# A change to a kernel

A Trainium2 kernel in raw Bass. Each change is traced through the code before it is run; then its result is given, and at the end why.

## The inputs

From the reference program:

~~~python
kernel_name = 'mk_gnn_ffn_d1_gnn_r8_443c77'
~~~

The reference program's inputs, by name, type and shape:

~~~text
x: float32 [6250, 256]
src: int32 [100000]
dst: int32 [100000]
L0_gnn_W: float32 [256, 256]
L0_gnn_a_src: float32 [8, 32]
L0_gnn_a_dst: float32 [8, 32]
L0_gnn_bias: float32 [256]
L0_ffn_W1: float32 [256, 1024]
L0_ffn_b1: float32 [1024]
L0_ffn_Wg: float32 [1024, 8]
L0_ffn_bg: float32 [8]
L0_ffn_Wd: float32 [8, 1024, 256]
L0_ffn_bd: float32 [8, 256]
~~~

## The kernel

This version passes the check below. Parts that the changes do not touch are left out, as marked.

~~~python
from contextlib import ExitStack
import numpy as np
import concourse.bass as bass
# ... lines 4 to 9 stand in the diff
AX = mybir.AxisListType
P = 128
NODES, EDGES, F = 6250, 100000, 256
HEADS, CH = 8, 32
HID, EXPERTS = 1024, 8
SLOPE, EPS = 0.2, 1e-5
NODE_TILES = -(-NODES // P)
GROUP = 4
GROUPS = -(-NODE_TILES // GROUP)
TILES = GROUPS * GROUP
LAST = NODES - (NODE_TILES - 1) * P
EDGE_TILES = -(-EDGES // P)
PAIRS = EDGE_TILES + NODE_TILES - 1
BATCH = 8
# ... lines 24 to 26 left out
RING = 4
BANKS = 4
# ... lines 29 to 35 stand in the diff
SORTED = SORTED_TILES * P
SPREAD = 40.0
HUGE = 3e38
GUARD = 1e-16 * float(np.exp(-SPREAD))
class Steps:
    def __init__(self, eng, sem):
        self.eng, self.sem, self.n = eng, sem, 0
    def then(self, ins):
        self.n += 1
        ins.then_inc(self.sem, 1)
        self.eng.wait_ge(self.sem, self.n)
def build(nc, x, src, dst, W, a_src, a_dst, bias, W1, b1, Wg, bg, Wd, bd, out):
    ctx = ExitStack()
    with ctx:
        def dram(name, shape, dt=F32):
            return nc.dram_tensor(name, shape, dt, kind="Internal").ap()
        def sb(name, shape, dt=F32):
            return ctx.enter_context(nc.sbuf_tensor(name, shape, dt))
        m = Shared()
# ... lines 55 to 64 stand in the diff
        m.iota_p = sb("iota_p", [P, 1])
        m.stats = sb("stats", [P, TILES, 6])
# ... lines 67 to 96 stand in the diff
def scope(nc):
    ctx = ExitStack()
    sem = lambda name: ctx.enter_context(nc.semaphore(name))
    sb = lambda name, shape, dt=F32: ctx.enter_context(nc.sbuf_tensor(name, shape, dt))
    ps = lambda name, shape=(P, 512): ctx.enter_context(nc.psum_tensor(name, list(shape), F32))
    return ctx, sem, sb, ps
# ... lines 103 to 119 left out
    ctx, sem, sb, ps = scope(nc)
# ... lines 121 to 138 left out
        first = sb("first", [P, PAIR_COLS])
# ... lines 140 to 143 left out
        bank = [ps(f"tab{k}") for k in range(8)]
        s_fill, s_pad, s_edges, s_last = sem("fill"), sem("pads_stored"), sem("edges_stored"), sem("lasts_loaded")
# ... lines 146 to 149 left out
        block = ctx.enter_context(nc.Block())
        @block.sync
        def _(sp):
            sp.dma_start(m.src_d[0:EDGES].rearrange("(a b) -> a b", a=16), src.rearrange("(a b) -> a b", a=16)).then_inc(s_edges, 16)
            sp.dma_start(m.dst_d[0:EDGES].rearrange("(a b) -> a b", a=16), dst.rearrange("(a b) -> a b", a=16)).then_inc(s_edges, 16)
            n = (EDGE_TILES - 1) * P
            with nc.allow_non_contiguous_dma(reason="the last destination of every full edge tile"):
                sp.dma_start(last_i[0:1, :], dst[0:n].rearrange("(t e) -> t e", e=P)[:, P - 1:P].rearrange("t a -> a t")).then_inc(s_last, 16)
            sp.wait_ge(s_fill, 2)
            sp.dma_start(m.src_d[EDGES:].rearrange("(a b) -> a b", b=PADC), pad_src[:, :]).then_inc(s_pad, 16)
            sp.dma_start(m.dst_d[EDGES:].rearrange("(a b) -> a b", b=PADC), pad_dst[:, :]).then_inc(s_pad, 16)
# ... lines 161 to 227 left out
def project(nc, m, x, W, a_src, a_dst):
    ctx, sem, sb, ps = scope(nc)
    with ctx:
# ... lines 231 to 234 left out
        wt = sb("wt", [P, KF, F + 2 * HEADS])
        xn = sb("xn", [P, GROUP, F])
        xt = sb("xt", [P, GROUP, F])
# ... lines 238 to 243 left out
        low = [ps(f"pt{k}") for k in range(4)]
        high = [ps(f"pm{k}") for k in range(4)]
# ... lines 246 to 248 left out
        s_xn, s_xfree, s_t, s_xt, s_mm, s_h = sem("xn_ready"), sem("xn_free"), sem("xn_transposed"), sem("xt_ready"), sem("h_done"), sem("h_kept")
        s_rows, s_ext, s_extT, s_extd, s_extb = (sem("rows_stored"), sem("extremes_ready"), sem("extremes_turned"),
            sem("extremes_diagonal"), sem("extremes_everywhere"))
        block = ctx.enter_context(nc.Block())
        @block.sync
        def _(sp):
            sp.wait_ge(s_xz, 1)
            full = (NODE_TILES - 1)
            for t0 in range(0, full, 12):
                sp.dma_start(m.xres[:, t0:t0 + 12, :], x[t0 * P:(t0 + 12) * P, :].rearrange("(t p) c -> p t c", p=P)).then_inc(s_x, 16)
            sp.dma_start(m.xres[0:LAST, full, :], x[full * P:, :]).then_inc(s_x, 16)
            with sp.Fori(0, GROUPS) as g:
                sp.wait_ge(s_h, (g + 1) * GROUP)
                sp.dma_start(m.rows_d[bass.ds(g * GROUP * P, GROUP * P), :].rearrange("(t p) c -> p t c", p=P),
                             m.acc[:, bass.ds(g * GROUP, GROUP), :]).then_inc(s_rows, 16)
        @block.gpsimd
        def _(g):
            g.memset(m.xres[:, NODE_TILES - 1:, :], 0.0).then_inc(s_xz, 1)
# ... lines 267 to 279 left out
        def _(v):
# ... lines 281 to 286 left out
            for k in range(KF):
                for n in range(2):
                    h0 = n * HEADS + k * (P // CH)
                    last = v.tensor_scalar(a_blk[:, k, h0:h0 + P // CH], head4[:, :], a_col[:, k, n:n + 1], None, ALU.mult)
# ... lines 291 to 298 stand in the diff
            v.sem_inc(s_var, 1)
            v.wait_ge(s_sd, 1)
            chain.then(v.reciprocal(m.rstd[:, :], m.rstd[:, :]))
            with v.Fori(0, GROUPS) as g:
                for k in range(GROUP):
                    t = g * GROUP + k
                    v.tensor_scalar(xn[:, k, :], m.xres[:, bass.ds(t, 1), :].squeeze(1), m.mean[:, bass.ds(t, 1)],
                                    m.rstd[:, bass.ds(t, 1)], ALU.subtract, ALU.mult).then_inc(s_xn, 1)
                for k in range(GROUP):
                    t = g * GROUP + k
                    v.wait_ge(s_mm, t + 1)
# ... lines 310 to 316 stand in the diff
            v.wait_ge(s_extT, 1)
            chain.then(v.tensor_reduce(ext_c[:, :], low[0][0:2 * HEADS, 0:P], axis=AX.X, op=ALU.max))
            v.tensor_scalar(ext_d[:, :], m.ident[0:2 * HEADS, 0:2 * HEADS], ext_c[:, 0:1], None, ALU.mult).then_inc(s_extd, 1)
            v.wait_ge(s_extb, 1)
            chain.then(v.tensor_copy(ext_b[:, :], low[1][:, 0:2 * HEADS]))
            dst_s, shift = m.score_t[:, :, 0:HEADS], m.score_t[:, :, HEADS:]
# ... lines 323 to 355 left out
def exact_bounds(nc, m):
    ctx, sem, sb, ps = scope(nc)
    with ctx:
        best = sb("best", [P, TILES, HEADS])
        idx1 = sb("idx1", [P, 1], I32)
        row1 = sb("row1", [P, ROW])
        hot1 = sb("hot1", [P, P])
        off1 = sb("off1", [P, P])
        held = sb("held", [P, HEADS, P])
        top = sb("top", [P, HEADS])
        bank = [ps(f"held_t{k}") for k in range(2)]
        s_i, s_r, s_held, s_t, s_c, s_b = sem("pair_idx_ready"), sem("pair_rows"), sem("held_ready"), sem("held_turned"), sem("pair_step"), sem("dve_step")
        STEPS = 4
        block = ctx.enter_context(nc.Block())
# ... lines 370 to 374 left out
        def _(g):
            with when_wide(g, mybir.EngineType.Pool):
                with g.Fori(0, PAIRS) as p:
                    g.wait_ge(s_i, p + 1)
                    g.nop(nofuse=True)
                    g.indirect_dma_start(out=row1[:, :], out_offset=None, in_=m.rows_d,
                                         in_offset=bass.IndirectOffsetOnAxis(ap=idx1[:, 0:1], axis=0)).then_inc(s_r, 16)
            g.nop(nofuse=True)
        @block.vector
# ... lines 384 to 390 stand in the diff
                    v.wait_ge(s_c, p * STEPS + 1)
                    v.tensor_scalar(off1[:, :], hot1[:, :], HUGE, HUGE, ALU.mult, ALU.subtract).then_inc(s_c, 1)
# ... lines 393 to 399 stand in the diff
                        skip_runtime_bounds_check_because="counts at most 48 turns")[1][0]
                    v.wait_ge(s_t, p + 1)
# ... lines 402 to 413 left out
        def _(pe):
            with when_wide(pe, mybir.EngineType.PE):
                with pe.Fori(0, PAIRS) as p:
                    pe.wait_ge(s_held, p + 1)
                    for h in range(HEADS):
                        last = pe.transpose(bank[h // 4][:, (h % 4) * P:(h % 4 + 1) * P], held[:, h, :], m.ident[:, :])
                    last.then_inc(s_t, 1)
            pe.nop(nofuse=True)
def own_edges(nc, m):
    ctx, sem, sb, ps = scope(nc)
    with ctx:
        own = sb("own", [P, TILES, HEADS])
        rest_b = sb("rest_b", [P, TILES, 2 * HEADS])
        s_chain, s_own, s_ownx = sem("dve_step"), sem("own_ready"), sem("own_exp")
        block = ctx.enter_context(nc.Block())
# ... lines 429 to 435 stand in the diff
            rest = rest_b[:, :, :]
            chain.then(v.tensor_copy(m.score_s[:, 0, :, :], m.score_t[:, :, :]))
            chain.then(v.tensor_tensor(rest, m.score_t[:, :, :], m.score_s[:, 0, :, :], ALU.subtract))
            chain.then(v.tensor_copy(m.score_s[:, 1, :, :], rest))
# ... lines 440 to 451 stand in the diff
        idx = sb("idx", [P, RING, BATCH], I32)
        rows = sb("rows", [P, RING, BATCH, ROW])
        msg = sb("msg", [P, 2, BATCH, ROW])
        hot = sb("hot", [P, 4, BATCH, P])
        hot_t = sb("hot_t", [P, 2, BATCH, P], BF16)
        dst_z = sb("dst_z", [P, 4, BATCH, 2 * HEADS])
# ... lines 458 to 463 left out
        s_dst, s_dz, s_z, s_e, s_msg = sem("dst_scores_ready"), sem("dst_scores_kept"), sem("z_ready"), sem("exp_ready"), sem("msg_ready")
        s_sum, s_acc, s_step = sem("sums_ready"), sem("sums_added"), sem("dve_step")
        block = ctx.enter_context(nc.Block())
# ... lines 467 to 476 left out
        def _(sp):
            pass
        @block.gpsimd
        def _(g):
            def gather(b, r, n):
                h = r % RING
                g.wait_ge(s_idx, b + 1)
                g.nop(nofuse=True)
                for k in range(BATCH):
                    g.indirect_dma_start(out=rows[:, h, k, :], out_offset=None, in_=m.rows_d,
                                         in_offset=bass.IndirectOffsetOnAxis(ap=idx[:, h, k:k + 1], axis=0)).then_inc(s_rows[h], 16)
            all_batches(g, gather)
        @block.scalar
        def _(a):
# ... lines 491 to 498 left out
            def keep_scores(b, r):
                a.wait_ge(s_dst, b + 1)
# ... lines 501 to 507 stand in the diff
            a.sem_inc(s_free, RING)
# ... lines 509 to 515 left out
        def _(v):
            def make_hot(b, r, ks=(0, BATCH)):
                n = ks[1] - ks[0]
                col = m.rel_t[:, bass.ds(b * BATCH + ks[0], n)]
                v.tensor_tensor(hot[:, r % 4, ks[0]:ks[1], :], m.iota[:, 0:P].unsqueeze(1).broadcast_to([P, n, P]),
                                col.unsqueeze(2).broadcast_to([P, n, P]), ALU.is_equal).then_inc(s_hot, 1)
            def add_sum(b, k, node):
# ... lines 523 to 525 left out
                a = m.acc[:, bass.ds(node, 1), :].squeeze(1)
# ... lines 527 to 542 stand in the diff
                v.scalar_tensor_tensor(zz, zz, SLOPE, zz, ALU.mult, ALU.max).then_inc(s_step, 1)
                if not first:
                    add_sum(b - 1, 5, last4[1])
                v.wait_ge(s_step, 2 * b + 2)
                v.tensor_tensor(zz, zz, dst_z[:, r % 4, :, HEADS:], ALU.subtract).then_inc(s_z, 1)
# ... lines 548 to 612 left out
def finish_attention(nc, m, bias):
    ctx, sem, sb, ps = scope(nc)
    with ctx:
        den = sb("den", [P, TILES, HEADS])
        bias_b = sb("bias_b", [P, F])
        s_bias, s_chain, s_var, s_sd = sem("bias_loaded"), sem("dve_step"), sem("variance_ready"), sem("deviation_ready")
        block = ctx.enter_context(nc.Block())
        @block.sync
        def _(sp):
            sp.dma_start(bias_b[:, :], bias.partition_broadcast(P)).then_inc(s_bias, 16)
        @block.scalar
        def _(a):
            a.wait_ge(s_var, 1)
            a.activation(m.rstd[:, :], m.rstd[:, :], ACT.Sqrt).then_inc(s_sd, 1)
# ... lines 627 to 634 stand in the diff
            chain.then(v.tensor_tensor(m.xres[:, :, :], m.xres[:, :, :], a, ALU.add))
# ... lines 636 to 638 left out
            v.sem_inc(s_var, 1)
# ... lines 640 to 642 left out
        def _(g):
            pass
        @block.tensor
        def _(pe):
            pass
def route(nc, m, W1, b1, Wg, bg):
    ctx, sem, sb, ps = scope(nc)
    with ctx:
# ... lines 651 to 657 stand in the diff
        before = sb("before", [P, TILES, EXPERTS])
        tot = sb("tot", [P, TILES, EXPERTS])
# ... lines 660 to 662 left out
        tok_i = sb("tok_i", [P, TILES], I32)
# ... lines 664 to 668 left out
        base = sb("base", [P, EXPERTS])
# ... lines 670 to 706 stand in the diff
        def _(a):
            a.wait_ge(s_w1, 32)
            with a.Fori(0, GROUPS) as g:
                for k in range(KH):
                    a.wait_ge(s_hid, g * KH + k + 1)
                    a.activation(ht[:, k, :], hid[k % 4][:, :], ACT.Gelu, bias=m.b1c[:, k:k + 1]).then_inc(s_ht, 1)
            a.wait_ge(s_max, 1)
            a.activation(logit[:, :, :], logit[:, :, :], ACT.Exp).then_inc(s_exp, 1)
        @block.vector
        def _(v):
            chain = Steps(v, s_chain)
# ... lines 718 to 736 stand in the diff
            chain.then(v.tensor_reduce(seen[:, :], logit[:, :, :], axis=AX.X, op=ALU.max))
            wide = seen[:, :].unsqueeze(2).broadcast_to([P, TILES, EXPERTS])
            v.tensor_tensor(logit[:, :, :], logit[:, :, :], wide, ALU.subtract).then_inc(s_max, 1)
            v.wait_ge(s_exp, 1)
# ... lines 741 to 749 stand in the diff
            for e in range(EXPERTS):
# ... lines 751 to 753 left out
            v.tensor_tensor(onehot[:, :, :], onehot[:, :, :], valid[:, :].unsqueeze(2).broadcast_to([P, TILES, EXPERTS]), ALU.mult).then_inc(s_oh, 1)
# ... lines 755 to 761 stand in the diff
                v.tensor_copy(run[1 - n][:, 0:s, :], run[n][:, 0:s, :])
                chain.then(v.tensor_tensor(run[1 - n][:, s:, :], run[n][:, s:, :], run[n][:, 0:TILES - s, :], ALU.add))
                n, s = 1 - n, 2 * s
            count = run[n][:, TILES - 1, :]
# ... lines 766 to 778 left out
            chain.then(v.tensor_tensor(before[:, :, :], before[:, :, :], tot[:, :, :], ALU.subtract))
# ... lines 780 to 934 stand in the diff
    import numpy as _np
# ... lines 936 to 940 left out
    for name in _INS:
        a = _np.ascontiguousarray(inputs[name])
        arrays[f"in_{name}_dram"] = a
        args.append(nc.dram_tensor(f"in_{name}_dram", a.shape, _mybir.dt.from_np(a.dtype), kind="ExternalInput").ap())
    args.append(nc.dram_tensor("out_dram", (NODES, F), F32, kind="ExternalOutput").ap())
# ... lines 946 to 948 left out
~~~

## The check

Each version is built for the chip and then run in the instruction-level simulator with its race detector on. The run must end, and the outputs must be finite and agree with the reference within bounds. A version can fail by a data race, a semaphore race, a deadlock, NaN or inf, wrong values, a read of memory that it has not written, or a refusal by the build. The simulator fills memory that was never written with NaN and refuses most reads of bytes that still belong to an earlier tile.

## Change 1, to the kernel above

~~~diff
--- before.py
+++ after.py
@@ -4,6 +4,7 @@
 from concourse import mybir
 F32 = mybir.dt.float32
 BF16 = mybir.dt.bfloat16
+F32R = mybir.dt.float32r
 I32 = mybir.dt.int32
 ALU = mybir.AluOpType
 ACT = mybir.ActivationFunctionType
@@ -29,7 +30,11 @@
 PARTS = 3
 PAIR_COLS = -(-(BATCHES + 3) * BATCH // P)
 PAIR_PAD = PAIR_COLS * P
-ROW = F + HEADS
+ROW = HEADS + F
+PROB, TOKEN = ROW + F, ROW + F + 1
+REC = ROW + F + 2
+SREC = REC - HEADS
+PAD_TOKEN = 1 << 14
 PAD_DST = 16384
 KF, KH = F // P, HID // P
 SORTED_TILES = (NODES + EXPERTS * (P - 1)) // P
@@ -55,10 +60,7 @@
         m.rows_d = dram("rows_d", (TILES * P, ROW))
         m.src_d = dram("src_d", (PAIR_PAD * P,), I32)
         m.dst_d = dram("dst_d", (PAIR_PAD * P,), I32)
-        m.sorted_d = dram("sorted_d", (SORTED, F))
-        m.y_d = dram("y_d", (SORTED, F))
-        m.xres = sb("xres", [P, TILES, F])
-        m.acc = sb("acc", [P, TILES, ROW])
+        m.sorted_d = dram("sorted_d", (SORTED, SREC))
         m.ident = sb("ident", [P, P])
         m.ones = sb("ones", [P, P])
         m.iota = sb("iota", [P, PAIR_PAD])
@@ -67,30 +69,30 @@
         m.mean = sb("mean", [P, TILES])
         m.rstd = sb("rstd", [P, TILES])
         m.tmp = sb("tmp", [P, TILES])
-        with ExitStack() as edge:
-            def esb(name, shape, dt=F32):
-                return edge.enter_context(nc.sbuf_tensor(name, shape, dt))
-            m.idx_t = esb("idx_t", [P, PAIR_PAD], I32)
-            m.rel_t = esb("rel_t", [P, PAIR_PAD])
-            m.node_t = esb("node_t", [1, PAIR_PAD], I32)
-            m.score_t = esb("score_t", [P, TILES, 2 * HEADS])
-            m.score_s = esb("score_s", [P, PARTS, TILES, 2 * HEADS], BF16)
-            pair_tables(nc, m, src, dst)
-            m.wide = esb("wide", [1, 1], I32)
-            project(nc, m, x, W, a_src, a_dst)
-            exact_bounds(nc, m)
-            own_edges(nc, m)
-            gather_edges(nc, m)
-        finish_attention(nc, m, bias)
-        m.w1 = sb("w1", [P, KF, HID])
         m.b1c = sb("b1c", [P, KH])
-        m.prob = sb("prob", [P, TILES])
-        m.pos = sb("pos", [P, TILES], I32)
         m.eid = sb("eid", [1, SORTED_TILES], I32)
-        if DEBUG:
-            dump(nc, m, out)
-            return
-        route(nc, m, W1, b1, Wg, bg)
+        with ExitStack() as records:
+            m.big = records.enter_context(nc.sbuf_tensor("big", [P, TILES, REC], F32, side="right"))
+            m.acc = m.big[:, :, 0:ROW]
+            m.xres = m.big[:, :, ROW:ROW + F]
+            with ExitStack() as edge:
+                def esb(name, shape, dt=F32):
+                    return edge.enter_context(nc.sbuf_tensor(name, shape, dt))
+                m.idx_t = esb("idx_t", [P, PAIR_PAD], I32)
+                m.rel_t = esb("rel_t", [P, PAIR_PAD])
+                m.node_t = esb("node_t", [1, PAIR_PAD], I32)
+                m.score_t = esb("score_t", [P, TILES, 2 * HEADS])
+                m.score_s = esb("score_s", [P, PARTS, TILES, 2 * HEADS], BF16)
+                m.wide = esb("wide", [1, 1], I32)
+                pair_tables(nc, m, src, dst)
+                project(nc, m, x, W, a_src, a_dst)
+                exact_bounds(nc, m)
+                own_edges(nc, m)
+                gather_edges(nc, m)
+            finish_attention(nc, m, bias)
+            m.w1h = sb("w1h", [P, KF, HID], F32R)
+            m.w1l = sb("w1l", [P, KF, HID], F32R)
+            route(nc, m, W1, b1, Wg, bg)
         experts(nc, m, Wd, bd, out)
 class Shared:
     pass
@@ -291,8 +293,9 @@
             last.then_inc(s_blk, 1)
             v.wait_ge(s_wa, 1)
             for k in range(KF):
-                v.tensor_copy(wt[:, k, 0:F], low[k][:, 0:F])
-                last = v.tensor_copy(wt[:, k, F:], low[2 + k][:, 0:2 * HEADS])
+                v.tensor_copy(wt[:, k, HEADS:ROW], low[k][:, 0:F])
+                v.tensor_copy(wt[:, k, 0:HEADS], low[2 + k][:, 0:HEADS])
+                last = v.tensor_copy(wt[:, k, ROW:], low[2 + k][:, HEADS:2 * HEADS])
             last.then_inc(s_wtc, 1)
             v.wait_ge(s_x, 80)
             layer_stats(v, m, chain)
@@ -310,7 +313,7 @@
                     v.tensor_copy(m.acc[:, bass.ds(t, 1), :].squeeze(1), high[k][:, 0:ROW])
                     v.tensor_copy(m.score_t[:, bass.ds(t, 1), 0:HEADS].squeeze(1), high[k][:, ROW:ROW + HEADS]).then_inc(s_h, 1)
             v.wait_ge(s_h, TILES)
-            as_h = m.acc[:, :, F:ROW].rearrange("p t h -> p h t")
+            as_h = m.acc[:, :, 0:HEADS].rearrange("p t h -> p h t")
             v.tensor_reduce(ext[:, 0:HEADS], as_h, axis=AX.X, op=ALU.max)
             chain.then(v.tensor_reduce(ext[:, HEADS:], as_h, axis=AX.X, op=ALU.min))
             v.tensor_scalar(ext[:, HEADS:], ext[:, HEADS:], -1.0, None, ALU.mult).then_inc(s_ext, 1)
@@ -384,7 +387,7 @@
         def _(v):
             with when_wide(v, mybir.EngineType.DVE):
                 chain = Steps(v, s_b)
-                chain.then(v.tensor_copy(best[:, :, :], m.acc[:, :, F:ROW]))
+                chain.then(v.tensor_copy(best[:, :, :], m.acc[:, :, 0:HEADS]))
                 with v.Fori(0, PAIRS) as p:
                     v.tensor_copy(idx1[:, :], m.idx_t[:, bass.ds(p, 1)]).then_inc(s_i, 1)
                     v.tensor_scalar(hot1[:, :], m.iota[:, 0:P], m.rel_t[:, bass.ds(p, 1)], None, ALU.is_equal).then_inc(s_c, 1)
@@ -393,7 +396,7 @@
                     v.wait_ge(s_c, p * STEPS + 2)
                     v.wait_ge(s_r, 16 * p + 16)
                     for h in range(HEADS):
-                        last = v.scalar_tensor_tensor(held[:, h, :], hot1[:, :], row1[:, F + h:F + h + 1], off1[:, :], ALU.mult, ALU.add)
+                        last = v.scalar_tensor_tensor(held[:, h, :], hot1[:, :], row1[:, h:h + 1], off1[:, :], ALU.mult, ALU.add)
                     last.then_inc(s_held, 1)
                     node = nc.values_load_multi_w_load_instructions(
                         m.node_t[0:1, bass.ds(p, 1)], engines=(mybir.EngineType.DVE,), min_val=0, max_val=NODE_TILES - 1,
@@ -429,7 +432,7 @@
         @block.scalar
         def _(a):
             a.wait_ge(s_own, 1)
-            a.activation(m.acc[:, :, F:ROW], own[:, :, :], ACT.Exp).then_inc(s_ownx, 1)
+            a.activation(m.acc[:, :, 0:HEADS], own[:, :, :], ACT.Exp).then_inc(s_ownx, 1)
         @block.vector
         def _(v):
             chain = Steps(v, s_chain)
@@ -440,12 +443,12 @@
             chain.then(v.tensor_tensor(rest, rest, m.score_s[:, 1, :, :], ALU.subtract))
             chain.then(v.tensor_copy(m.score_s[:, 2, :, :], rest))
             dst_s, shift = m.score_t[:, :, 0:HEADS], m.score_t[:, :, HEADS:]
-            chain.then(v.tensor_tensor(own[:, :, :], dst_s, m.acc[:, :, F:ROW], ALU.add))
+            chain.then(v.tensor_tensor(own[:, :, :], dst_s, m.acc[:, :, 0:HEADS], ALU.add))
             chain.then(v.scalar_tensor_tensor(own[:, :, :], own[:, :, :], SLOPE, own[:, :, :], ALU.mult, ALU.max))
             v.tensor_tensor(own[:, :, :], own[:, :, :], shift, ALU.subtract).then_inc(s_own, 1)
             v.wait_ge(s_ownx, 1)
-            hh = m.acc[:, :, 0:F].rearrange("p t (h c) -> p t h c", h=HEADS)
-            chain.then(v.tensor_tensor(hh, hh, m.acc[:, :, F:ROW].unsqueeze(3).broadcast_to([P, TILES, HEADS, CH]), ALU.mult))
+            hh = m.acc[:, :, HEADS:ROW].rearrange("p t (h c) -> p t h c", h=HEADS)
+            chain.then(v.tensor_tensor(hh, hh, m.acc[:, :, 0:HEADS].unsqueeze(3).broadcast_to([P, TILES, HEADS, CH]), ALU.mult))
 def gather_edges(nc, m):
     ctx, sem, sb, ps = scope(nc)
     with ctx:
@@ -501,7 +504,7 @@
                 a.activation(dst_z[:, r % 4, :, :], dsts[:, 0:BATCH * 2 * HEADS].rearrange("p (k c) -> p k c", k=BATCH), ACT.Copy).then_inc(s_dz, 1)
             def batch(b, r, n):
                 a.wait_ge(s_z, b + 1)
-                a.activation(msg[:, r % 2, :, F:ROW], z[:, r % 2, :, :], ACT.Exp).then_inc(s_e, 1)
+                a.activation(msg[:, r % 2, :, 0:HEADS], z[:, r % 2, :, :], ACT.Exp).then_inc(s_e, 1)
                 give_idx(b + RING - 1, r + RING - 1)
                 turned(b + 2, r + 2)
                 keep_scores(b + 1, r + 1)
@@ -527,16 +530,16 @@
                 v.tensor_tensor(a, a, sums[k % BANKS][:, 0:ROW], ALU.add).then_inc(s_acc, 1)
             def messages(b, r, q):
                 h = r % 2
-                v.tensor_tensor(msg[:, h, q:q + 2, 0:F].rearrange("p k (h c) -> p k h c", h=HEADS),
-                                rows[:, r % RING, q:q + 2, 0:F].rearrange("p k (h c) -> p k h c", h=HEADS),
-                                msg[:, h, q:q + 2, F:ROW].unsqueeze(3).broadcast_to([P, 2, HEADS, CH]), ALU.mult).then_inc(s_msg, 1)
+                v.tensor_tensor(msg[:, h, q:q + 2, HEADS:ROW].rearrange("p k (h c) -> p k h c", h=HEADS),
+                                rows[:, r % RING, q:q + 2, HEADS:ROW].rearrange("p k (h c) -> p k h c", h=HEADS),
+                                msg[:, h, q:q + 2, 0:HEADS].unsqueeze(3).broadcast_to([P, 2, HEADS, CH]), ALU.mult).then_inc(s_msg, 1)
             def batch(b, r, n, first=False):
                 h = r % 2
                 zz = z[:, h, :, :]
                 last4 = None if first else node_tiles(mybir.EngineType.DVE, b * BATCH - 4, 4)
                 v.wait_ge(s_rows[r % RING], 16 * BATCH * (n + 1))
                 v.wait_ge(s_dz, b + 1)
-                v.tensor_tensor(zz, rows[:, r % RING, :, F:ROW], dst_z[:, r % 4, :, 0:HEADS], ALU.add).then_inc(s_step, 1)
+                v.tensor_tensor(zz, rows[:, r % RING, :, 0:HEADS], dst_z[:, r % 4, :, 0:HEADS], ALU.add).then_inc(s_step, 1)
                 if not first:
                     add_sum(b - 1, 4, last4[0])
                 v.wait_ge(s_step, 2 * b + 1)
@@ -627,8 +630,8 @@
         @block.vector
         def _(v):
             chain = Steps(v, s_chain)
-            a = m.acc[:, :, 0:F]
-            chain.then(v.tensor_scalar(den[:, :, :], m.acc[:, :, F:ROW], GUARD, None, ALU.add))
+            a = m.acc[:, :, HEADS:ROW]
+            chain.then(v.tensor_scalar(den[:, :, :], m.acc[:, :, 0:HEADS], GUARD, None, ALU.add))
             chain.then(v.reciprocal(den[:, :, :], den[:, :, :]))
             ah = a.rearrange("p t (h c) -> p t h c", h=HEADS)
             chain.then(v.tensor_tensor(ah, ah, den[:, :, :].unsqueeze(3).broadcast_to([P, TILES, HEADS, CH]), ALU.mult))
@@ -651,7 +654,12 @@
         wg = sb("wg", [P, KH, EXPERTS])
         bg_b = sb("bg_b", [P, EXPERTS])
         xn = sb("xn2", [P, GROUP, F])
-        xt = sb("xt2", [P, KF, GROUP * P])
+        w1 = sb("w1", [P, KF, HID])
+        xh = sb("xh2", [P, KF, GROUP * P], F32R)
+        xl = sb("xl2", [P, KF, GROUP * P], F32R)
+        gate_s = sb("gate_s", [EXPERTS, GROUP * P])
+        prob = sb("prob", [P, TILES])
+        pos = sb("pos", [P, TILES], I32)
         ht = sb("ht", [P, KH, GROUP * P])
         logit = sb("logit", [P, TILES, EXPERTS])
         onehot = sb("onehot", [P, TILES, EXPERTS])
@@ -670,37 +678,40 @@
         ends = sb("ends", [1, SORTED_TILES, EXPERTS])
         eid_f = sb("eid_f", [1, SORTED_TILES])
         pos_f = sb("pos_f", [P, TILES])
-        zeros = sb("zeros", [P, F])
+        zeros = sb("zeros", [P, SREC])
         turned = [ps(f"turned{k}") for k in range(KF)]
         hid = [ps(f"hid{k}") for k in range(4)]
         gate = ps("gate")
-        totals = ps("totals")
+        gate_t = ps("gate_t")
         s_w1, s_wg, s_zero, s_zeroed, s_tok = sem("w1_loaded"), sem("wg_loaded"), sem("zeros_made"), sem("sorted_zeroed"), sem("token_ids")
-        s_xn, s_t, s_xt, s_hid, s_ht, s_gate, s_kept = (sem("xn_ready"), sem("xn_turned"), sem("xt_ready"), sem("hidden_done"),
-            sem("gelu_done"), sem("gates_done"), sem("gates_kept"))
+        s_xn, s_t, s_xt, s_hid, s_ht, s_gate, s_kept, s_gt, s_gback = (sem("xn_ready"), sem("xn_turned"), sem("xt_ready"), sem("hidden_done"),
+            sem("gelu_done"), sem("gates_done"), sem("gates_kept"), sem("gates_out"), sem("gates_turned"))
+        s_wsplit, s_split, s_fill = sem("w1_split"), sem("high_parts"), sem("fill_number")
         s_chain, s_max, s_exp, s_oh, s_cnt, s_pos, s_scat = (sem("dve_step"), sem("max_taken"), sem("exp_done"), sem("onehot_ready"),
             sem("counted"), sem("places_ready"), sem("tokens_sorted"))
         block = ctx.enter_context(nc.Block())
         @block.sync
         def _(sp):
-            sp.dma_start(m.w1[:, :, :], W1.rearrange("(k p) c -> p k c", p=P)).then_inc(s_w1, 16)
+            sp.dma_start(w1[:, :, :], W1.rearrange("(k p) c -> p k c", p=P)).then_inc(s_w1, 16)
             with nc.allow_non_contiguous_dma(reason="a bias over the partitions"):
                 sp.dma_start(m.b1c[:, :], b1.rearrange("(k p) -> p k", p=P)).then_inc(s_w1, 16)
             sp.dma_start(wg[:, :, :], Wg.rearrange("(k p) c -> p k c", p=P)).then_inc(s_wg, 16)
             sp.dma_start(bg_b[:, :], bg.partition_broadcast(P)).then_inc(s_wg, 16)
-            sp.wait_ge(s_zero, 1)
+            sp.wait_ge(s_fill, 1)
             sp.dma_start(m.sorted_d.rearrange("(t p) c -> p t c", p=P),
-                         zeros[:, :].unsqueeze(1).broadcast_to([P, SORTED_TILES, F])).then_inc(s_zeroed, 16)
+                         zeros[:, :].unsqueeze(1).broadcast_to([P, SORTED_TILES, SREC])).then_inc(s_zeroed, 16)
         @block.gpsimd
         def _(g):
             g.memset(zeros[:, :], 0.0).then_inc(s_zero, 1)
+            g.wait_ge(s_zero, 1)
+            g.memset(zeros[:, SREC - 1:].bitcast(I32), PAD_TOKEN).then_inc(s_fill, 1)
             g.iota(tok_i[:, :], [[P, TILES]], base=0, channel_multiplier=1).then_inc(s_tok, 1)
             g.wait_ge(s_zeroed, 16)
             g.wait_ge(s_pos, 1)
             for t in range(NODE_TILES):
                 n = P if t < NODE_TILES - 1 else LAST
-                g.indirect_dma_start(out=m.sorted_d, out_offset=bass.IndirectOffsetOnAxis(ap=m.pos[0:n, t:t + 1], axis=0),
-                                     in_=m.acc[0:n, t, 0:F], in_offset=None).then_inc(s_scat, 16)
+                g.indirect_dma_start(out=m.sorted_d, out_offset=bass.IndirectOffsetOnAxis(ap=pos[0:n, t:t + 1], axis=0),
+                                     in_=m.big[0:n, t, HEADS:REC], in_offset=None).then_inc(s_scat, 16)
             g.wait_ge(s_scat, 16 * NODE_TILES)
             g.nop(nofuse=True)
         @block.scalar
@@ -718,19 +729,46 @@
             def normal(to, t):
                 return v.tensor_scalar(to, m.xres[:, bass.ds(t, 1), :].squeeze(1),
                                        m.mean[:, bass.ds(t, 1)], m.rstd[:, bass.ds(t, 1)], ALU.subtract, ALU.mult)
-            with v.Fori(0, GROUPS) as g:
-                for k in range(GROUP):
-                    t = g * GROUP + k
-                    last = normal(xn[:, k, :], t)
+            def normals(g):
+                for k in range(GROUP):
+                    last = normal(xn[:, k, :], g * GROUP + k)
                 last.then_inc(s_xn, 1)
                 for k in range(GROUP):
-                    normal(m.acc[:, bass.ds(g * GROUP + k, 1), 0:F].squeeze(1), g * GROUP + k)
+                    normal(m.acc[:, bass.ds(g * GROUP + k, 1), HEADS:ROW].squeeze(1), g * GROUP + k)
+            def split_x(g):
                 v.wait_ge(s_t, g + 1)
                 for f in range(KF):
-                    last = v.tensor_copy(xt[:, f, :], turned[f][:, :])
+                    v.tensor_copy(xh[:, f, :], turned[f][:, :]).then_inc(s_split, 1)
+                v.wait_ge(s_split, 2 * g + 4)
+                for f in range(KF):
+                    last = v.tensor_tensor(xl[:, f, :], turned[f][:, :], xh[:, f, :].bitcast(F32), ALU.subtract)
                 last.then_inc(s_xt, 1)
+            def keep_gates(g):
+                v.wait_ge(s_gback, g + 1)
+                v.tensor_copy(logit[:, bass.ds(g * GROUP, GROUP), :], gate_t[:, 0:GROUP * EXPERTS].rearrange("p (t e) -> p t e", e=EXPERTS)).then_inc(s_kept, 1)
+            def group(g, first=False, last=False):
+                if not last:
+                    normals(g + 1)
+                if not first:
+                    keep_gates(g - 1)
+                if not last:
+                    split_x(g + 1)
                 v.wait_ge(s_gate, g + 1)
-                v.tensor_copy(logit[:, bass.ds(g * GROUP, GROUP), :], gate[:, 0:GROUP * EXPERTS].rearrange("p (t e) -> p t e", e=EXPERTS)).then_inc(s_kept, 1)
+                v.tensor_copy(gate_s[:, :], gate[0:EXPERTS, :]).then_inc(s_gt, 1)
+            v.wait_ge(s_w1, 32)
+            for f in range(KF):
+                v.tensor_copy(m.w1h[:, f, :], w1[:, f, :]).then_inc(s_split, 1)
+            v.wait_ge(s_split, 2)
+            for f in range(KF):
+                last = v.tensor_tensor(m.w1l[:, f, :], w1[:, f, :], m.w1h[:, f, :].bitcast(F32), ALU.subtract)
+            last.then_inc(s_wsplit, 1)
+            normals(0)
+            split_x(0)
+            group(0, first=True)
+            with v.Fori(1, GROUPS - 1) as g:
+                group(g)
+            group(GROUPS - 1, last=True)
+            keep_gates(GROUPS - 1)
             v.wait_ge(s_kept, GROUPS)
             v.wait_ge(s_wg, 32)
             chain.then(v.tensor_tensor(logit[:, :, :], logit[:, :, :], bg_b[:, :].unsqueeze(1).broadcast_to([P, TILES, EXPERTS]), ALU.add))
@@ -741,9 +779,11 @@
             chain.then(v.tensor_reduce(seen[:, :], logit[:, :, :], axis=AX.X, op=ALU.add))
             chain.then(v.reciprocal(seen[:, :], seen[:, :]))
             chain.then(v.tensor_tensor(logit[:, :, :], logit[:, :, :], wide, ALU.mult))
-            chain.then(v.tensor_reduce(m.prob[:, :], logit[:, :, :], axis=AX.X, op=ALU.max))
-            chain.then(v.tensor_tensor(logit[:, :, :], logit[:, :, :], m.prob[:, :].unsqueeze(2).broadcast_to([P, TILES, EXPERTS]), ALU.is_ge))
+            chain.then(v.tensor_reduce(prob[:, :], logit[:, :, :], axis=AX.X, op=ALU.max))
+            chain.then(v.tensor_tensor(logit[:, :, :], logit[:, :, :], prob[:, :].unsqueeze(2).broadcast_to([P, TILES, EXPERTS]), ALU.is_ge))
             v.wait_ge(s_tok, 1)
+            v.tensor_copy(m.big[:, :, PROB:PROB + 1], prob[:, :].unsqueeze(2))
+            chain.then(v.tensor_copy(m.big[:, :, TOKEN:TOKEN + 1].bitcast(I32), tok_i[:, :].unsqueeze(2)))
             chain.then(v.tensor_copy(valid[:, :], tok_i[:, :]))
             chain.then(v.tensor_scalar(valid[:, :], valid[:, :], float(NODES), None, ALU.is_lt))
             chain.then(v.memset(seen[:, :], 0.0))
@@ -755,7 +795,7 @@
             v.wait_ge(s_cnt, 1)
             flat = lambda b: b[:, :, :].rearrange("p t e -> p (t e)")
             v.tensor_copy(flat(before), turned[0][:, 0:TILES * EXPERTS])
-            chain.then(v.tensor_copy(flat(tot), totals[:, 0:TILES * EXPERTS]))
+            chain.then(v.tensor_copy(flat(tot), turned[1][:, 0:TILES * EXPERTS]))
             chain.then(v.tensor_copy(flat(run[0]), flat(tot)))
             n, s = 0, 1
             while s < TILES:
@@ -780,155 +820,196 @@
             chain.then(v.tensor_tensor(before[:, :, :], before[:, :, :], base[:, :].unsqueeze(1).broadcast_to([P, TILES, EXPERTS]), ALU.add))
             chain.then(v.tensor_tensor(before[:, :, :], before[:, :, :], onehot[:, :, :], ALU.mult))
             chain.then(v.tensor_reduce(pos_f[:, :], before[:, :, :], axis=AX.X, op=ALU.add))
-            v.tensor_copy(m.pos[:, :], pos_f[:, :]).then_inc(s_pos, 1)
+            v.tensor_copy(pos[:, :], pos_f[:, :]).then_inc(s_pos, 1)
             chain.then(v.tensor_tensor(ends[:, :, :], m.iota[0:1, 0:SORTED_TILES].unsqueeze(2).broadcast_to([1, SORTED_TILES, EXPERTS]),
                                        cum[c][0:1, :].unsqueeze(1).broadcast_to([1, SORTED_TILES, EXPERTS]), ALU.is_ge))
             chain.then(v.tensor_reduce(eid_f[:, :], ends[:, :, :], axis=AX.X, op=ALU.add))
             chain.then(v.tensor_scalar(m.eid[:, :], eid_f[:, :], float(EXPERTS - 1), None, ALU.min))
         @block.tensor
         def _(pe):
-            pe.wait_ge(s_w1, 32)
-            pe.wait_ge(s_wg, 32)
-            pe.sem_inc(s_ht, 4)
-            with pe.Fori(0, GROUPS) as g:
+            def turn_x(g):
                 pe.wait_ge(s_xn, g + 1)
                 for k in range(GROUP):
                     for f in range(KF):
                         last = pe.transpose(turned[f][:, k * P:(k + 1) * P], xn[:, k, f * P:(f + 1) * P], m.ident[:, :])
                 last.then_inc(s_t, 1)
+            def turn_gates(g):
+                pe.wait_ge(s_gt, g + 1)
+                pe.nop(nofuse=True)
+                for k in range(GROUP):
+                    last = pe.transpose(gate_t[:, k * EXPERTS:(k + 1) * EXPERTS], gate_s[:, k * P:(k + 1) * P], m.ident[0:EXPERTS, 0:EXPERTS])
+                last.then_inc(s_gback, 1)
+            def group(g, first=False, last=False):
                 pe.wait_ge(s_xt, g + 1)
                 for k in range(KH):
                     pe.wait_ge(s_ht, g * KH + k + 1)
-                    for f in range(KF):
-                        last = pe.matmul(hid[k % 4][:, :], m.w1[:, f, k * P:(k + 1) * P], xt[:, f, :], start=(f == 0), stop=(f == KF - 1))
-                    last.then_inc(s_hid, 1)
-                pe.wait_ge(s_ht, (g + 1) * KH + 4)
-                for k in range(GROUP):
-                    for f in range(KH):
-                        last = pe.matmul(gate[:, k * EXPERTS:(k + 1) * EXPERTS], ht[:, f, k * P:(k + 1) * P], wg[:, f, :], start=(f == 0), stop=(f == KH - 1))
-                last.then_inc(s_gate, 1)
+                    hidden_chunk(pe, m, hid[k % 4], xh, xl, k).then_inc(s_hid, 1)
+                    if k == 1 and not first:
+                        turn_gates(g - 1)
+                if not last:
+                    turn_x(g + 1)
+                for f in range(KH):
+                    pe.wait_ge(s_ht, g * KH + f + 5)
+                    done = pe.matmul(gate[0:EXPERTS, :], wg[:, f, :], ht[:, f, :], start=(f == 0), stop=(f == KH - 1))
+                done.then_inc(s_gate, 1)
+            pe.wait_ge(s_wsplit, 1)
+            pe.wait_ge(s_wg, 32)
+            pe.sem_inc(s_ht, 4)
+            turn_x(0)
+            group(0, first=True)
+            with pe.Fori(1, GROUPS - 1) as g:
+                group(g)
+            group(GROUPS - 1, last=True)
+            turn_gates(GROUPS - 1)
             pe.wait_ge(s_oh, 1)
             oh = onehot[:, :, :].rearrange("p t e -> p (t e)")
             pe.matmul(turned[0][:, 0:TILES * EXPERTS], upper[:, :], oh, start=True, stop=True)
-            pe.matmul(totals[:, 0:TILES * EXPERTS], m.ones[:, :], oh, start=True, stop=True).then_inc(s_cnt, 1)
+            pe.matmul(turned[1][:, 0:TILES * EXPERTS], m.ones[:, :], oh, start=True, stop=True).then_inc(s_cnt, 1)
+def hidden_chunk(pe, m, bank, xh, xl, k):
+    passes = [(w, x, f) for f in range(KF) for w, x in ((m.w1h, xh), (m.w1h, xl), (m.w1l, xh))]
+    for n, (w, x, f) in enumerate(passes):
+        done = pe.matmul(bank[:, :], w[:, f, k * P:(k + 1) * P], x[:, f, :], start=(n == 0), stop=(n == len(passes) - 1))
+    return done
 def experts(nc, m, Wd, bd, out):
     ctx, sem, sb, ps = scope(nc)
     with ctx:
-        wd = sb("wd", [P, EXPERTS, KH, F])
-        bd_r = sb("bd_r", [1, EXPERTS, F])
-        flat, at = m.acc[:, :, :].rearrange("p t c -> p (t c)"), 0
-        views = []
-        for a, b, c in ((2, GROUP, F), (2, GROUP, F), (1, KF, GROUP * P), (1, KH, GROUP * P)):
-            views.append(flat[:, at:at + a * b * c].rearrange("p (a b c) -> p a b c", a=a, b=b))
-            at += a * b * c
-        xs, yb, xt, ht = views[0], views[1], views[2].squeeze(1), views[3].squeeze(1)
+        wdh = sb("wdh", [P, EXPERTS, KH, F], F32R)
+        wdl = sb("wdl", [P, EXPERTS, KH, F], F32R)
+        bd_b = sb("bd_b", [P, EXPERTS, F])
+        rec = sb("rec", [P, 2, GROUP, SREC])
+        wraw = rec[:, :, :, :].rearrange("p a b c -> p (a b c)")[:, 0:2 * KH * F].rearrange("p (a k c) -> p a k c", a=2, k=KH)
+        xh = sb("xh3", [P, KF, GROUP * P], F32R)
+        xl = sb("xl3", [P, KF, GROUP * P], F32R)
+        hh = sb("hh", [P, 2, GROUP * P], F32R)
+        hl = sb("hl", [P, 2, GROUP * P], F32R)
+        hf = sb("hf", [P, 2, GROUP * P])
+        res = sb("res", [P, 2, GROUP, F])
         turned = [ps(f"xturned{k}") for k in range(KF)]
-        hid = [ps(f"xhid{k}") for k in range(4)]
-        ybank = [ps(f"ybank{k}") for k in range(2)]
-        s_wd, s_bd, s_xs, s_t, s_xt = sem("wd_loaded"), sem("bd_loaded"), [sem(f"tokens_loaded{k}") for k in range(2)], sem("tokens_turned"), sem("xt_ready")
-        s_hid, s_ht, s_y, s_yk, s_ys = sem("hidden_done"), sem("gelu_done"), sem("y_done"), sem("y_kept"), [sem(f"y_stored{k}") for k in range(2)]
-        s_back, s_out, s_fin = sem("y_back"), sem("out_ready"), sem("out_stored")
+        hid = [ps(f"xhid{k}") for k in range(2)]
+        ybank = [ps(f"ybank{k}") for k in range(GROUP)]
+        s_raw, s_wh, s_wl, s_bd = [sem(f"wd_loaded{k}") for k in range(2)], sem("wd_high"), sem("wd_low"), sem("bd_loaded")
+        s_rec, s_t, s_xh, s_xt = [sem(f"tokens_loaded{k}") for k in range(2)], sem("tokens_turned"), sem("x_high"), sem("x_split")
+        s_hid, s_ht, s_hl = sem("hidden_done"), sem("gelu_done"), sem("gelu_low")
+        s_y, s_biased, s_res, s_out = sem("y_done"), sem("y_biased"), sem("result_ready"), [sem(f"results_stored{k}") for k in range(2)]
         block = ctx.enter_context(nc.Block())
         SG = SORTED_TILES // GROUP // 2
-        def rows(table, g):
-            return table[bass.ds(g * GROUP * P, GROUP * P), :].rearrange("(t p) c -> p t c", p=P)
+        def group_experts(engine, g):
+            return nc.values_load_multi_w_load_instructions(
+                m.eid[0:1, bass.ds(g * GROUP, GROUP)], engines=(engine,), min_val=0, max_val=EXPERTS - 1,
+                skip_runtime_bounds_check_because="the smaller of a count and 7")[1]
         @block.sync
         def _(sp):
-            sp.dma_start(bd_r[:, :, :], bd.unsqueeze(0)).then_inc(s_bd, 16)
-            sp.sem_inc(s_t, 2)
+            sp.dma_start(bd_b[:, :, :], bd.partition_broadcast(P)).then_inc(s_bd, 16)
+            for e in range(EXPERTS):
+                if e >= 2:
+                    sp.wait_ge(s_wl, e - 1)
+                sp.dma_start(wraw[:, e % 2, :, :], Wd[e].rearrange("(k p) c -> p k c", p=P)).then_inc(s_raw[e % 2], 16)
+            sp.wait_ge(s_wl, EXPERTS)
             for h in range(2):
-                sp.dma_start(xs[:, h, :, :], m.sorted_d[h * GROUP * P:(h + 1) * GROUP * P, :].rearrange("(t p) c -> p t c", p=P)).then_inc(s_xs[h], 16)
-            for e in range(EXPERTS):
-                sp.dma_start(wd[:, e, :, :], Wd[e].rearrange("(k p) c -> p k c", p=P)).then_inc(s_wd, 16)
+                sp.dma_start(rec[:, h, :, :], m.sorted_d[h * GROUP * P:(h + 1) * GROUP * P, :].rearrange("(t p) c -> p t c", p=P)).then_inc(s_rec[h], 16)
             with sp.Fori(1, SG) as i:
                 for h in range(2):
-                    sp.wait_ge(s_t, 2 * i + h + 1)
-                    sp.dma_start(xs[:, h, :, :], rows(m.sorted_d, 2 * i + h)).then_inc(s_xs[h], 16)
-            for g in range(GROUPS - 1):
-                sp.wait_ge(s_out, (g + 1) * GROUP)
-                sp.dma_start(out[g * GROUP * P:(g + 1) * GROUP * P, :].rearrange("(t p) c -> p t c", p=P),
-                             m.xres[:, g * GROUP:(g + 1) * GROUP, :]).then_inc(s_fin, 16)
-            sp.wait_ge(s_out, NODE_TILES)
-            sp.dma_start(out[(NODE_TILES - 1) * P:, :], m.xres[0:LAST, NODE_TILES - 1, :]).then_inc(s_fin, 16)
-            sp.wait_ge(s_fin, 16 * GROUPS)
+                    sp.wait_ge(s_out[h], 16 * GROUP * i)
+                    sp.dma_start(rec[:, h, :, :], m.sorted_d[bass.ds((2 * i + h) * GROUP * P, GROUP * P), :].rearrange("(t p) c -> p t c", p=P)).then_inc(s_rec[h], 16)
+            for h in range(2):
+                sp.wait_ge(s_out[h], 16 * GROUP * SG)
         @block.gpsimd
         def _(g):
-            for h in range(2):
-                g.wait_ge(s_ys[h], 16 * (SG + 1))
-            for t in range(NODE_TILES):
-                n = P if t < NODE_TILES - 1 else LAST
-                g.indirect_dma_start(out=m.acc[0:n, t, 0:F], out_offset=None, in_=m.y_d,
-                                     in_offset=bass.IndirectOffsetOnAxis(ap=m.pos[0:n, t:t + 1], axis=0)).then_inc(s_back, 16)
+            with g.Fori(0, SG) as i:
+                for h in range(2):
+                    for k in range(GROUP):
+                        g.wait_ge(s_res, (2 * i + h) * GROUP + k + 1 + GROUP)
+                        g.nop(nofuse=True)
+                        g.indirect_dma_start(out=out, out_offset=bass.IndirectOffsetOnAxis(ap=rec[:, h, k, SREC - 1:].bitcast(I32), axis=0),
+                                             in_=res[:, h, k, :], in_offset=None, bounds_check=NODES - 1, oob_is_err=False).then_inc(s_out[h], 16)
         @block.scalar
         def _(a):
+            for e in range(EXPERTS):
+                a.wait_ge(s_raw[e % 2], 16 * (e // 2 + 1))
+                a.activation(wdh[:, e, :, :], wraw[:, e % 2, :, :], ACT.Copy).then_inc(s_wh, 1)
             with a.Fori(0, SG) as i:
                 for h in range(2):
                     g = 2 * i + h
                     for k in range(KH):
                         a.wait_ge(s_hid, g * KH + k + 1)
-                        a.activation(ht[:, k, :], hid[k % 4][:, :], ACT.Gelu, bias=m.b1c[:, k:k + 1]).then_inc(s_ht, 1)
-                    a.wait_ge(s_yk, (g + 1) * GROUP + 2)
-                    a.dma_start(rows(m.y_d, g), yb[:, h, :, :]).then_inc(s_ys[h], 16)
+                        a.wait_ge(s_hl, g * KH + k + 1)
+                        a.activation(hh[:, k % 2, :], hid[k % 2][:, :], ACT.Gelu, bias=m.b1c[:, k:k + 1])
+                        a.activation(hf[:, k % 2, :], hid[k % 2][:, :], ACT.Gelu, bias=m.b1c[:, k:k + 1]).then_inc(s_ht, 1)
         @block.vector
         def _(v):
+            def split_x(g):
+                v.wait_ge(s_t, g + 1)
+                for f in range(KF):
+                    last = v.tensor_copy(xh[:, f, :], turned[f][:, :])
+                last.then_inc(s_xh, 1)
+                v.wait_ge(s_xh, g + 1)
+                for f in range(KF):
+                    last = v.tensor_tensor(xl[:, f, :], turned[f][:, :], xh[:, f, :].bitcast(F32), ALU.subtract)
+                last.then_inc(s_xt, 1)
+            def group(g, h, last=False):
+                expert = group_experts(mybir.EngineType.DVE, g)
+                for k in range(KH):
+                    v.wait_ge(s_ht, g * KH + k + 3)
+                    v.tensor_tensor(hl[:, k % 2, :], hf[:, k % 2, :], hh[:, k % 2, :].bitcast(F32), ALU.subtract).then_inc(s_hl, 1)
+                if not last:
+                    split_x(g + 1)
+                for k in range(GROUP):
+                    v.wait_ge(s_y, g * GROUP + k + 1)
+                    v.tensor_tensor(res[:, h, k, :], ybank[k][:, 0:F], bd_b[:, bass.ds(expert[k], 1), :].squeeze(1), ALU.add).then_inc(s_biased, 1)
+                for k in range(GROUP):
+                    v.wait_ge(s_biased, g * GROUP + k + 1)
+                    v.scalar_tensor_tensor(res[:, h, k, :], res[:, h, k, :], rec[:, h, k, 2 * F:2 * F + 1],
+                                           rec[:, h, k, F:2 * F], ALU.mult, ALU.add).then_inc(s_res, 1)
+            v.wait_ge(s_bd, 16)
+            for e in range(EXPERTS):
+                v.wait_ge(s_wh, e + 1)
+                v.tensor_tensor(wdl[:, e, :, :], wraw[:, e % 2, :, :], wdh[:, e, :, :].bitcast(F32), ALU.subtract).then_inc(s_wl, 1)
+            v.sem_inc(s_hl, 2)
+            split_x(0)
+            with v.Fori(0, SG - 1) as i:
+                for h in range(2):
+                    group(2 * i + h, h)
             for h in range(2):
-                v.sem_inc(s_ys[h], 16)
-            with v.Fori(0, SG) as i:
-                for h in range(2):
-                    g = 2 * i + h
-                    v.wait_ge(s_t, g + 3)
-                    for f in range(KF):
-                        last = v.tensor_copy(xt[:, f, :], turned[f][:, :])
-                    last.then_inc(s_xt, 1)
-                    v.wait_ge(s_ys[h], 16 * (i + 1))
-                    for k in range(GROUP):
-                        v.wait_ge(s_y, g * GROUP + k + 1)
-                        v.tensor_copy(yb[:, h, k, :], ybank[k % 2][:, 0:F]).then_inc(s_yk, 1)
-            v.wait_ge(s_back, 16 * NODE_TILES)
-            for t in range(NODE_TILES):
-                n = P if t < NODE_TILES - 1 else LAST
-                v.scalar_tensor_tensor(m.xres[0:n, t, :], m.acc[0:n, t, 0:F], m.prob[0:n, t:t + 1], m.xres[0:n, t, :], ALU.mult, ALU.add).then_inc(s_out, 1)
+                group(2 * SG - 2 + h, h, last=(h == 1))
         @block.tensor
         def _(pe):
-            pe.sem_inc(s_ht, 4)
-            pe.sem_inc(s_yk, 2)
-            pe.wait_ge(s_bd, 16)
-            pe.wait_ge(s_wd, 16 * EXPERTS)
-            with pe.Fori(0, SG) as i:
+            def turn_x(g, h, i):
+                pe.wait_ge(s_rec[h], 16 * (i + 1))
+                for k in range(GROUP):
+                    for f in range(KF):
+                        last = pe.transpose(turned[f][:, k * P:(k + 1) * P], rec[:, h, k, f * P:(f + 1) * P], m.ident[:, :])
+                last.then_inc(s_t, 1)
+            def group(g, h, i, last=False):
+                expert = group_experts(mybir.EngineType.PE, g)
+                def down(k):
+                    pe.wait_ge(s_hl, g * KH + k + 3)
+                    for t in range(GROUP):
+                        if k == 0:
+                            pe.wait_ge(s_res, g * GROUP + t + 1)
+                        y, cols = ybank[t][:, 0:F], slice(t * P, (t + 1) * P)
+                        high, low = (w[:, bass.ds(expert[t], 1), k, :].squeeze(1) for w in (wdh, wdl))
+                        pe.matmul(y, hh[:, k % 2, cols], high, start=(k == 0), stop=False)
+                        pe.matmul(y, hh[:, k % 2, cols], low, start=False, stop=False)
+                        done = pe.matmul(y, hl[:, k % 2, cols], high, start=False, stop=(k == KH - 1))
+                        if k == KH - 1:
+                            done.then_inc(s_y, 1)
+                pe.wait_ge(s_xt, g + 1)
+                for k in range(KH):
+                    pe.wait_ge(s_ht, g * KH + k + 1)
+                    hidden_chunk(pe, m, hid[k % 2], xh, xl, k).then_inc(s_hid, 1)
+                    if k > 0:
+                        down(k - 1)
+                if not last:
+                    turn_x(g + 1, 1 - h, i + h)
+                down(KH - 1)
+            pe.sem_inc(s_ht, 2)
+            pe.sem_inc(s_res, GROUP)
+            turn_x(0, 0, 0)
+            with pe.Fori(0, SG - 1) as i:
                 for h in range(2):
-                    g = 2 * i + h
-                    pe.wait_ge(s_xs[h], 16 * (i + 1))
-                    for k in range(GROUP):
-                        for f in range(KF):
-                            last = pe.transpose(turned[f][:, k * P:(k + 1) * P], xs[:, h, k, f * P:(f + 1) * P], m.ident[:, :])
-                    last.then_inc(s_t, 1)
-                    pe.wait_ge(s_xt, g + 1)
-                    for k in range(KH):
-                        pe.wait_ge(s_ht, g * KH + k + 1)
-                        for f in range(KF):
-                            last = pe.matmul(hid[k % 4][:, :], m.w1[:, f, k * P:(k + 1) * P], xt[:, f, :], start=(f == 0), stop=(f == KF - 1))
-                        last.then_inc(s_hid, 1)
-                    _, expert = nc.values_load_multi_w_load_instructions(
-                        m.eid[0:1, bass.ds(g * GROUP, GROUP)], engines=(mybir.EngineType.PE,), min_val=0, max_val=EXPERTS - 1,
-                        skip_runtime_bounds_check_because="the smaller of a count and 7")
-                    pe.wait_ge(s_ht, (g + 1) * KH + 4)
-                    for k in range(GROUP):
-                        pe.wait_ge(s_yk, g * GROUP + k + 1)
-                        for f in range(KH):
-                            pe.matmul(ybank[k % 2][:, 0:F], ht[:, f, k * P:(k + 1) * P], wd[:, bass.ds(expert[k], 1), f, :].squeeze(1), start=(f == 0), stop=False)
-                        pe.matmul(ybank[k % 2][:, 0:F], m.ones[0:1, :], bd_r[0:1, bass.ds(expert[k], 1), :].squeeze(1), start=False, stop=True).then_inc(s_y, 1)
-DEBUG = False
-def dump(nc, m, out):
-    ctx, sem, sb, ps = scope(nc)
-    with ctx:
-        s = sem("out_stored")
-        block = ctx.enter_context(nc.Block())
-        @block.sync
-        def _(sp):
-            full = NODE_TILES - 1
-            sp.dma_start(out[0:full * P, :].rearrange("(t p) c -> p t c", p=P), m.xres[:, 0:full, :]).then_inc(s, 16)
-            sp.dma_start(out[full * P:, :], m.xres[0:LAST, full, :]).then_inc(s, 16)
-            sp.wait_ge(s, 32)
+                    group(2 * i + h, h, i)
+            for h in range(2):
+                group(2 * SG - 2 + h, h, SG - 1, last=(h == 1))
 _INS = ['x', 'src', 'dst', 'L0_gnn_W', 'L0_gnn_a_src', 'L0_gnn_a_dst', 'L0_gnn_bias', 'L0_ffn_W1', 'L0_ffn_b1', 'L0_ffn_Wg',
         'L0_ffn_bg', 'L0_ffn_Wd', 'L0_ffn_bd']
 def kernel(**inputs):
~~~

### Trace

1. Hunks in order.
 - F32R is named.
 - Layout constants: ROW becomes HEADS+F = 264, PROB = 520, TOKEN = 521, REC = 522, SREC = 514.
 - `m.big` [P, 52, 522] on side "right"; `m.acc` and `m.xres` become views of it. `y_d`, `prob`, `pos` and `w1` leave the shared set; `w1h` and `w1l` join it.
 - project, exact_bounds, own_edges, gather_edges, finish_attention: scores move to columns 0:8, features to 8:264.
 - route: w1 and x are split high/low in F32R, the gate is computed transposed and turned back through `gate_t`, groups are software-pipelined, and `big` rows are scattered with prob and token.
 - experts: rewritten with three-pass matmuls, records `rec`, and a direct scatter to `out`. The debug dump goes.

2. Column layout. `wt[:, k, HEADS:ROW]` gets W, `wt[:, k, 0:HEADS]` gets source scores, `wt[:, k, ROW:]` gets `low[2 + k][:, HEADS:2*HEADS]`. The a_blk columns are `h0 = n*HEADS + ...`, so 0:8 is source and 8:16 destination. `high[k][:, 0:ROW]` goes to acc and `high[k][:, ROW:ROW + HEADS]` to score_t, still the destination scores. Does a printed read keep F:ROW? `as_h`, `best`, `row1[:, h:h + 1]`, `own`, `msg`, `rows`, `den` and `a` are all changed consistently; `add_sum` uses 0:ROW on both sides.

3. Space. Edge phase: `big` is 52*522*4 = 108576 B against 53248+54912 = 108160 before; b1c and eid add 256, so growth is 672 B. Taking PAIR_PAD = 896 from 830 pairs, the printed gather buffers are rows 33792, msg 16896, hot 16384, hot_t 4096, dst_z 2048, idx 128. The edge tables are 19072 plus a small `wide`, and the persistent ones about 6.8 kB. With `big` this is about 207.8 kB, and a z of [P, 2, 8, 8] would make it near 208.3 kB. The Trainium skill puts usable space at about 208 KiB = 212992 B. Lines 458 to 463 are left out; about 4.6 KB remains for them.
 Experts: wdh+wdl 131072, bd_b 8192, rec 16448, xh+xl 8192, hh+hl+hf 12288, res 8192: 184384. w1h+w1l 16384 and persistent about 6816 give 207584, so about 5 KB are free. `big` is on the right and is released by `records` before experts; w1h sits on the left after the edge tables have gone. This fits.

4. PSUM: route has turned 2, hid 4, gate, gate_t = 8 banks. Experts has 2+2+4 = 8. Each output is at most 512 fp32.

5. Route, DVE start. `s_split` gets 2 from w1h, and the wait is 2. split_x(0) adds 2 and waits `2*g + 4` = 4; g=5 waits 14 = 2+12; g=12 waits 28 = 2+26. All exact.

6. Can normals(g+1) overwrite xn under the transposes of g? DVE passed split_x(g), which waited `s_t` ≥ g+1, the increment of the last transpose. Closed. Can turn_x(g+1) overwrite `turned` under split_x(g)? PE group(g) first waits `s_xt` ≥ g+1, after xl was formed. Can split_x(g+1) overwrite xh under group g's matmuls? It waits `s_t` ≥ g+2, which PE posts after all eight chunks; the Trainium skill states matmuls start and complete in program order.

7. Gates. `s_ht` starts at 4. Gate matmul f waits g*8+f+5, so gelu f is done. `gate` is reused in group g+1 only after turn_gates(g) waited `s_gt` ≥ g+1 at k==1. `gate_s` is overwritten after `s_gate` ≥ g+2, behind turn_gates(g) on PE. `gate_t`: turn_gates(g) waits for `s_gt` g+1, posted after keep_gates(g-1) on DVE. For g=0, 1, 12 the two sides advance alternately: DVE group(1) needs `s_gback` ≥ 1, which PE posts in group(1) after chunk 1, needing `s_xt` ≥ 2, already given in DVE group(0). At the tail PE turn_gates(12) waits `s_gt` 13, then keep_gates(12) runs. No cycle.

8. Gate legality: wg[:, f, :] is [128,8] stationary, ht [128,512] moving, output [8,512]. The turn-back uses gate_s [8,128] with an 8x8 identity. w1h, w1l, xh, xl are F32R on both operands; DVE and ACT write them. Subtractions read one PSUM and one SBUF tensor, which the Trainium skill permits (at most one PSUM input).

9. Record scatter. `m.big[0:n, t, HEADS:REC]` has 514 columns: normalised x, residual, prob, token. PROB and TOKEN are copied after prob's chained wait and after `s_tok`; `s_pos` follows on DVE, and gpsimd waits for it and for `s_zeroed`. The fill number is written after `g.wait_ge(s_zero, 1)`, and sp waits `s_fill`. Thus padding rows have token 16384. Every byte of sorted_d is written first.

10. Experts, weights. wraw covers 4096 of rec's 4112 elements per partition. Load e≥2 waits `s_wl` ≥ e-1, i.e. e-2 fully split; e=7 waits 6, matching slot 1's e=5. rec loads wait `s_wl` ≥ 8. PE reaches wdh only through `s_rec`, ordered behind these.

11. Experts, hidden loop. Chunk k waits `s_ht` ≥ g*8+k+1 with 2 preset, so gelu k-2 freed the bank. Does ACT overwrite hh[k%2] under down(k-2)? PE order is chunk k-1, down(k-2), chunk k, so `s_hid` for k implies it. ACT's `s_hl` wait (2 preset) makes subtraction k-2 done, freeing hf. hl[k%2] is rewritten after gelu k, after down(k-2). At a boundary, chunk 0 of g+1 follows down(7) of g. Does split_x(g+1) block down(7)? DVE has finished all eight subtractions before it, and turn_x(g+1) precedes down(7) on PE. No cycle.

12. ybank accumulation spans k=0..7 in one bank per t, with one start. down(0) waits `s_res` ≥ g*4+t+1 with 4 preset: result t of group g-1 is done, so its bank was read. The presets come from PE before its first chunk, hence before any other engine's increment of `s_ht` or `s_res`.

13. rec and out, taking SORTED_TILES = 56, SG = 7. turn_x(g+1, 1-h, i+h): h=0 waits `s_rec[1]` ≥ 16(i+1); h=1 waits `s_rec[0]` ≥ 16(i+2); group 12's waits 112 = 16*7, and there are 1+6 loads. A reload waits `s_out[h]` ≥ 64i, all four scatters complete, which follow `s_res` and so all DVE and PE reads. res[h] of group g+2 is reached only after that reload. Does a shared `s_out[h]` mix groups? The next same-h group starts only after the full count.

14. Output. Record column 512 is prob, 256:512 residual, 513 token, as read. Padding 16384 exceeds bounds_check 6249 with `oob_is_err=False`, so it is dropped. Each of 6250 tokens occurs once, giving every out row once and no duplicate index.

15. Registers for `expert[k]` dynamic slices grow on PE and DVE; the printed lines show no limit, and the Trainium skill does not say. The `side="right"` argument likewise rests on the builder.

16. No fault follows from the printed lines. The riskiest new access is the reload of rec under its three readers, closed by `sp.wait_ge(s_out[h], 16 * GROUP * i)`. The remaining risk is a build refusal over space in the gather or the register use. The forecast is a pass.

Verdict before the run: it passes the check (chance of passing: 77 in 100).

### Result

The version passed the check.

## Why change 1 passed

A near version deadlocked:

~~~text
DeadlockException: Deadlock detected!
simulate(): machine quiescent with 27 timeline(s) still parked — deadlock:
  core 0 I-4347: parked on SemWait { wait: SyncWait { sync_type: semaphore, id: 195, ant_name: Some("wd_low"), wait_mode: sem_ge_imm, wait_value: Some(1), wait_reg: None }, receive_overhead_ns: 0 }
  core 0 I-4411: parked on SemWait { wait: SyncWait { sync_type: semaphore, id: 207, ant_name: Some("result_ready"), wait_mode: sem_ge_reg, wait_value: None, wait_reg: Some("Pool_tmp_4408") }, receive_overhead_ns: 8 }
[cut]
~~~

From that version to this one:

~~~diff
--- before.py
+++ after.py
@@ -900,9 +900,9 @@
         @block.sync
         def _(sp):
+            sp.dma_start(bd_b[:, :, :], bd.partition_broadcast(P)).then_inc(s_bd, 16)
             for e in range(EXPERTS):
                 if e >= 2:
                     sp.wait_ge(s_wl, e - 1)
                 sp.dma_start(wraw[:, e % 2, :, :], Wd[e].rearrange("(k p) c -> p k c", p=P)).then_inc(s_raw[e % 2], 16)
-            sp.dma_start(bd_b[:, :, :], bd.partition_broadcast(P)).then_inc(s_bd, 16)
             sp.wait_ge(s_wl, EXPERTS)
             for h in range(2):
~~~

The easiest place to break is the start of `experts`, where Vector waits for the bias load and sync's weight staging waits for Vector. Vector begins with `v.wait_ge(s_bd, 16)` and only afterwards splits weights, each split giving `.then_inc(s_wl, 1)`. The sync engine loads two weight blocks freely, then at e = 2 runs `sp.wait_ge(s_wl, e - 1)`, that is `s_wl` ≥ 1.

In this version sync issues `sp.dma_start(bd_b[:, :, :], bd.partition_broadcast(P)).then_inc(s_bd, 16)` ahead of that loop. Vector's wait is therefore met without any `s_wl`, and the splits then release loads 2 to 7.

In the near version the same load stood after the loop. Sync needed `s_wl` ≥ 1 to reach it, while Vector needed `s_bd` to give the first `s_wl`: a cycle on every schedule. The message shows I-4347 parked on `wd_low` with wait value 1, which matches e = 2. I-4411, on `result_ready` through a Pool register, is the gpsimd scatter wait, a consequence. Vector's parked wait on `bd_loaded` falls in the cut part, so it is likely rather than shown.

The rule comes from the code: an engine must not wait on work that itself needs a load the engine issues later. No run on a chip is shown.

The trace in hindsight. The forecast was right, but the deciding order went unchecked. Step 10 traced `s_wl` through e = 7 and never named `s_bd`, though `v.wait_ge(s_bd, 16)` stands before every split; that load's place in front of the loop is what prevents the deadlock.
Step 8 is false in "DVE and ACT write them": `w1h`, `w1l`, `xh` and `xl` are written by Vector only; ACT writes `wdh` and `hh`. It is also false in "Subtractions read one PSUM and one SBUF tensor": that holds for `xl`; those for `m.w1l`, `wdl` and `hl` read two SBUF tensors.
Step 3's gather sum rested on left-out lines and step 15 on the builder; the pass settles that this build has the space, accepts `side="right"` and has enough registers.

To carry over. When a change makes one queue refill staging buffers behind another engine's progress, list every wait that engine makes before its first progress increment, and check that each load it needs from that queue is issued ahead of the refill wait.
